# A change to a kernel

A Trainium2 kernel in Tile. Each change is traced through the code before it is run; then its result is given, and at the end why.

## The inputs

From the reference program:

~~~python
kernel_name = 'mk_adaln_d2_jaxref_r8_508d01'
~~~

The reference program's inputs, by name, type and shape:

~~~text
L0_attn_x: float32 [32, 256, 128]
L0_attn_Wq: float32 [128, 128]
L0_attn_bq: float32 [128]
L0_attn_Wk: float32 [128, 128]
L0_attn_bk: float32 [128]
L0_attn_Wv: float32 [128, 128]
L0_attn_bv: float32 [128]
L0_attn_Wo: float32 [128, 128]
L0_attn_bo: float32 [128]
L0_attn_slopes: float32 [16]
L0_ffn_router_weight: float32 [128, 16]
L0_ffn_gate_up_proj: float32 [16, 128, 128]
L0_ffn_gate_up_proj_bias: float32 [16, 128]
L0_ffn_down_proj: float32 [16, 64, 128]
L0_ffn_down_proj_bias: float32 [16, 128]
L0_c: float32 [32, 128]
L0_wmod: float32 [128, 768]
L1_attn_W_query: float32 [16, 128, 8]
L1_attn_W_key: float32 [16, 128, 8]
L1_attn_W_val: float32 [16, 128, 8]
L1_attn_W_out: float32 [16, 8, 128]
L1_ffn_router_w: float32 [16, 128]
L1_ffn_Wg: float32 [16, 128, 64]
L1_ffn_Wu: float32 [16, 128, 64]
L1_ffn_Wd: float32 [16, 64, 128]
L1_ffn_Sg: float32 [128, 256]
L1_ffn_Su: float32 [128, 256]
L1_ffn_Sd: float32 [256, 128]
L1_ffn_shared_gate_w: float32 [128, 1]
L1_c: float32 [32, 128]
L1_wmod: float32 [128, 768]
~~~

## The kernel

This version passes the check below. Parts that the changes do not touch are left out, as marked.

~~~python
import math
from contextlib import ExitStack
import concourse.bass as bass
import concourse.tile as tile
from concourse import mybir
from concourse.masks import make_identity
from concourse._compat import with_exitstack
F32 = mybir.dt.float32
U32 = mybir.dt.uint32
I32 = mybir.dt.int32
AF = mybir.ActivationFunctionType
ALU = mybir.AluOpType
AX = mybir.AxisListType
PSUM = bass.MemoryType.PSUM
B, S, D = 32, 256, 128
H, HD = 16, 8
E, FI, FS = 16, 64, 256
EPS = 1e-5
P = 128
CB = 2
CT = CB * S
NT = CT // P
NCHUNK = B // CB
NQ = S // P
G, J, R = 2, 8, 16
ST, A, W = 4, 2, 32
R_ROW, R_COL = HD, HD + 1
# ... lines 28 to 34 stand in the diff
        self.k = k
        self.first, self.end = GROUPS[k]
        self.l = self.first // NCHUNK
        self.tokens = (self.end - self.first) * CT
        self.stride = self.tokens + P
# ... lines 40 to 49 stand in the diff
@with_exitstack
def two_layers(
    ctx: ExitStack,
    tc: tile.TileContext,
    x: bass.AP,
    cT0: bass.AP,
    cT1: bass.AP,
    wmod0: bass.AP,
    wmod1: bass.AP,
    vecs: bass.AP,
    bv: bass.AP,
    sel: bass.AP,
    wq0: bass.AP,
    wk0: bass.AP,
    wv0: bass.AP,
    wo0: bass.AP,
    wr0: bass.AP,
    wg0: bass.AP,
    wu0: bass.AP,
    wd0: bass.AP,
    bd0: bass.AP,
    wq1: bass.AP,
    wk1: bass.AP,
    wv1: bass.AP,
    wo1: bass.AP,
    wr1: bass.AP,
    wg1: bass.AP,
    wu1: bass.AP,
    wd1: bass.AP,
    sg1: bass.AP,
    su1: bass.AP,
    sd1: bass.AP,
    out: bass.AP,
):
    nc = tc.nc
    scale = 1.0 / math.sqrt(HD)
    et = mybir.EngineType
    const = ctx.enter_context(tc.tile_pool(name="const", bufs=1))
    work = ctx.enter_context(tc.tile_pool(name="work", bufs=2))
    once = ctx.enter_context(tc.tile_pool(name="once", bufs=1))
    small = ctx.enter_context(tc.tile_pool(name="small", bufs=2))
    expp = ctx.enter_context(tc.tile_pool(name="expp", bufs=4))
    psc = ctx.enter_context(tc.tile_pool(name="psc", bufs=1, space=PSUM))
    ppv = ctx.enter_context(tc.tile_pool(name="ppv", bufs=1, space=PSUM))
    mm = ctx.enter_context(tc.tile_pool(name="pmm", bufs=1, space=PSUM))
    pe_ = ctx.enter_context(tc.tile_pool(name="pex", bufs=1, space=PSUM))
# ... lines 96 to 107 stand in the diff
        tc.manual_schedule(engines={et.PE, et.Activation, et.DVE, et.Pool, et.SP})
    )
    early, behind_, late = {}, {}, {}
    def plan(at, where_, f, *args):
        where_.setdefault(at, []).append((f, args))
    def place_for(name, shape):
        return const.tile(shape, F32, tag=name, name=name)
    def loaded(name, src, shape, eng=None):
        t = place_for(name, shape)
        (eng or nc.sync).dma_start(t, src)
        return t
    def loaded_at(step, name, src, shape):
        t = place_for(name, shape)
        plan(step, early, nc.sync.dma_start, t, src)
# ... lines 122 to 126 left out
    cts = [place_for(f"ct{l}", [P, B]) for l in range(2)]
# ... lines 128 to 135 left out
    for c in range(2, NCHUNK):
# ... lines 137 to 139 left out
    plan(-8, early, nc.sync.dma_start, wms[0][:, 2 * D :], wmod0[:, 2 * D :])
    wr = [loaded_at(-5, "wr0", wr0, [P, E])]
    plan(-4, early, nc.sync.dma_start, cts[1], cT1)
    plan(-3, early, nc.sync.dma_start, wms[1], wmod1)
# ... lines 144 to 148 left out
    plan(44, early, nc.sync.dma_start, wr1g[:, :E], wr1)
# ... lines 150 to 153 left out
    ident = const.tile([P, P], F32, tag="ident", name="ident")
    make_identity(nc, ident)
    mhalf = const.tile([P, NT], F32, tag="mhalf", name="mhalf")
    nc.gpsimd.memset(mhalf, -0.5)
    pos = once.tile([P, NT, FI], F32, tag="s", name="pos").rearrange("p q n -> p (q n)")
    nc.gpsimd.iota(pos, [[1, S]], base=0, channel_multiplier=0, allow_small_or_imprecise_dtypes=True)
    iota_e = const.tile([P, NT, E], F32, tag="iota_e", name="iota_e")
    vaug = [
        const.tile([P, NT, G * ST, A, W], F32, tag=f"vaug{i}", name=f"vaug{i}") for i in range(2)
    ]
    mpad = [const.tile([P, G, NQ, J, R], F32, tag=f"mpad{i}", name=f"mpad{i}") for i in range(2)]
    bqs = const.tile([P, G], F32, tag="bqs", name="bqs")
    masks = const.tile([P, A], F32, tag="masks", name="masks")
    kones = const.tile([P, A], F32, tag="kones", name="kones")
    chosen = const.tile([P, NCHUNK, NT, 2], F32, tag="chosen", name="chosen")
    rowed = const.tile([P, NCHUNK, 2, NT], F32, tag="rowed", name="rowed")
    kadd = const.tile([P, G, S], F32, tag="kadd", name="kadd")
    ones = const.tile([P, P], F32, tag="ones", name="ones")
    part = const.tile([P, 1], F32, tag="part", name="part")
    below = const.tile([P, P], F32, tag="below", name="below")
    ebase = {
# ... lines 175 to 181 stand in the diff
    aT = const.tile([FI + 1, NT, P], F32, tag="aT", name="aT")
    def constants_1():
        for i in range(2):
            nc.gpsimd.memset(mpad[i], 0.0)
        nc.vector.tensor_scalar(
            bqs, vec[:, V_BQ : V_BQ + G], scale, vec[:, V_QONE : V_QONE + 1], ALU.mult, ALU.add
        )
        nc.vector.tensor_reduce(
            masks, ident.rearrange("p (j a r) -> p a j r", a=A, r=R), AX.XY, ALU.add
        )
        nc.vector.tensor_scalar(kones, masks, vec[:, V_KONE : V_KONE + 1], None, ALU.mult)
        for g in range(G):
            nc.vector.tensor_scalar(
                kadd[:, g, :], pos, vec[:, V_SK + g : V_SK + g + 1], vec[:, V_BK + g : V_BK + g + 1], ALU.mult, ALU.add
            )
    def constants_2():
        for i in range(2):
            nc.gpsimd.memset(vaug[i], 0.0)
            for a in range(A):
                nc.gpsimd.memset(vaug[i][:, :, :, a, a * R + HD : a * R + HD + 1], 1.0)
    def constants_3():
# ... lines 203 to 211 stand in the diff
        for s_, t in ebase.items():
            nc.vector.tensor_scalar(t, iota_e, float(s_), None, ALU.mult)
        nc.vector.tensor_scalar(upto, pos[:E, :E], part[:E], None, ALU.is_ge)
        nc.vector.tensor_copy(wr1g[:, E : E + 1], vec[:, V_SG : V_SG + 1])
        for g in groups:
            nc.sync.dma_start(hs[g.k][E * g.stride :, :], empty)
    scattered = [[] for _ in groups]
    returned = [[] for _ in groups]
    def apart(ins, group, kept):
        tc.declare_no_dep(ins.ins, group=group, reason="rows of their own")
        tc.add_to_no_dep_group(group, ins.ins)
        kept.append(ins.ins)
    def behind(ins, kept):
        for k in kept:
            tc.add_manual_dep(
                ins.ins,
                k.name,
                mybir.DependencyInfo(mybir.DependencyClass.Sync, mybir.DependencyReason.DATA),
                reason="reads rows of any of them",
            )
    def per_seq(t, i):
        return t[:, i * S : (i + 1) * S]
    def of_seq(t):
        return t.rearrange("p (i n) d -> p i n d", i=CB)
    def wide_row(r):
        return r.unsqueeze(2).to_broadcast([P, CB, NT // CB, D])
    def where(C):
        return divmod(C, NCHUNK)
    def group_of(C):
        return next((g for g in groups if g.first <= C < g.end), None)
    qas, kas, krs, q2s, exs, pvs, cus, ctxs = {}, {}, {}, {}, {}, {}, {}, {}
    xns, hTs, cxs, ps, routes, sts, zts = {}, {}, {}, {}, {}, {}, {}
    gbs, bcs, wogs, hrows, places, slots, yts, cnts = {}, {}, {}, {}, {}, {}, {}, {}
    def unit(t):
        b, w = divmod(t, 4)
        C, w2 = divmod(b, CB * G)
        return C, w2 // G, w2 % G, w // 2, w % 2
    NU = CHUNKS * CB * G * 4
    AHEAD = 10
    other_homes = []
    def bank(n, name):
        return pe_.tile([P, CT], F32, tag=f"e{n}", name=name)
    def single(name):
        if other_homes:
            return bank(other_homes.pop(0), name)
        return mm.tile([P, CT], F32, tag="mm", name=name)
    mods, acts = {}, {}
    def condition(l):
        sig = small.tile([P, B], F32, tag="sig", name=f"sig{l}")
        nc.scalar.activation(sig, cts[l], AF.Tanh, scale=0.5)
        nc.vector.tensor_scalar(sig, sig, 0.5, 0.5, ALU.mult, ALU.add)
        acts[l] = small.tile([P, B], F32, tag="silu", name=f"silu{l}")
        nc.vector.tensor_tensor(acts[l], cts[l], sig, ALU.mult)
    def mod_columns(l, p):
        for k in range(2):
            nc.tensor.matmul(
                p[:, k * B : (k + 1) * B],
# ... lines 269 to 273 left out
    def keep_columns(l, p):
        mods[l] = const.tile([P, 2, B], F32, tag=f"mod{l}", name=f"mod{l}")
        nc.vector.tensor_copy(mods[l].rearrange("p k b -> p (k b)"), p[:, : 2 * B])
        nc.vector.tensor_scalar(mods[l][:, 1, :], mods[l][:, 1, :], 1.0, None, ALU.add)
    def mod_rows(l):
        def pe(p):
            nc.tensor.matmul(p[:B, : 4 * D], acts[l], wms[l][:, 2 * D : 6 * D], start=True, stop=True)
        def others(p):
            r = once.tile([P, NT, P], F32, tag="xT", name=f"r{l}")[:B]
            nc.vector.tensor_copy(r.rearrange("p k d -> p (k d)"), p[:B, : 4 * D])
            nc.vector.tensor_scalar(r[:, 2, :], r[:, 2, :], 1.0, None, ALU.add)
            t = work.tile([P, NT, D], F32, tag="yw", bufs=3, name=f"sgn{l}")[:B]
            for k in (0, 3):
                nc.vector.tensor_scalar(t[:, 0, :], r[:, k, :], 0.0, 2.0, ALU.is_ge, ALU.mult)
                nc.vector.tensor_scalar(t[:, 1, :], r[:, k, :], -1.0, 0.25, ALU.mult, ALU.max)
# ... lines 289 to 325 left out
    def stats(C, ab, n):
# ... lines 327 to 336 left out
        if n == 1:
            ve = small.tile([P, NT], F32, tag=f"ve{ab}", name=f"ve{u}")
            nc.vector.tensor_scalar(ve, mv[:, :, 1], EPS, None, ALU.add)
            sts[C, ab] = ve, mv
    def power(C, ab):
        ve, mv = sts[C, ab]
        rstd = small.tile([P, NT], F32, tag=f"rstd{ab}", name=f"rstd_{ab}{C}")
        nc.gpsimd.tensor_tensor(rstd, ve, mhalf, ALU.pow)
        sts[C, ab] = rstd, mv
    def offset(C, ab):
        rstd, mv = sts[C, ab]
        off = small.tile([P, NT], F32, tag=f"off{ab}", name=f"off_{ab}{C}")
        nc.vector.scalar_tensor_tensor(off, mv[:, :, 0], -1.0, rstd, ALU.mult, ALU.mult)
        sts[C, ab] = off, rstd
    def norm(C, ab, n):
        l, c = where(C)
        u = f"_{ab}{C}"
# ... lines 354 to 364 left out
    def turned(xn, u):
        p = single(f"xnT{u}")
        for t in range(NT):
            nc.tensor.transpose(p[:, t * P : (t + 1) * P], xn(t), ident)
# ... lines 369 to 371 left out
    def mod_a(C):
        l, c = where(C)
        hTs[C] = once.tile([P, CT], F32, tag="hT", name=f"hT_a{C}")
# ... lines 375 to 383 left out
    def fetch_rows(C):
        l, c = where(C)
        bcs[C] = work.tile([P, CB, 3, D], F32, tag="bc", name=f"bc_{C}")
# ... lines 387 to 395 left out
    def add_bias(C):
        l, c = where(C)
        if l == 0:
            nc.vector.tensor_tensor(
                of_seq(xs[c]), of_seq(xs[c]), wide_row(gbs[C]), ALU.add
            )
    def gate_wo(C):
        l, c = where(C)
        wogs[C] = once.tile([P, CB, D], F32, tag="wog", name=f"wog_{C}")
        nc.gpsimd.tensor_tensor(
            wogs[C], wo[l].unsqueeze(1).to_broadcast([P, CB, D]), bcs[C][:, :, 0, :], ALU.mult
        )
    def h_rows(C):
        xn = xns[C, "b"]
        nc.gpsimd.tensor_tensor(of_seq(xn), of_seq(xn), wide_row(bcs[C][:, :, 2, :]), ALU.mult)
        hrows[C] = work.tile([P, NT, 2, HR], F32, tag="hrow", name=f"hrow_{C}")
        nc.gpsimd.tensor_tensor(
            hrows[C][:, :, 0, :D].rearrange("p (i n) d -> p i n d", i=CB),
            of_seq(xn),
            wide_row(bcs[C][:, :, 1, :]),
            ALU.add,
        )
# ... lines 418 to 425 stand in the diff
    def keep_h(C):
        hTs[C, "b"] = (
            once.tile([P, CT], F32, tag="kr", name=f"hT_b{C}")
            if C == LAST - 1
            else work.tile([P, CT], F32, tag="hTb", name=f"hT_b{C}")
        )
        nc.scalar.copy(hTs[C, "b"], ps["tb", C])
    def logits(C):
        l, c = where(C)
        lp = mm.tile([P, NT, E + l], F32, tag="mm", name=f"lp_{C}")
        for t in range(NT):
            nc.tensor.matmul(
                lp[:, t, :], hTs[C, "b"][:, t * P : (t + 1) * P], wr[l], start=True, stop=True
            )
        routes[C] = router(lp, C)
    def route(C):
        if C != LAST:
            next(routes[C])
    everyone = []
    def router(lp, C):
        l, c = where(C)
        u = f"_{C}"
# ... lines 448 to 454 stand in the diff
        if l == 0:
            nc.vector.tensor_copy(val, lp)
            yield
            two(0)
            yield
            two(1)
            two(2)
            yield
            two(3)
            d = small.tile([P, NT, 2], F32, tag="d", name=f"d{u}")
            nc.vector.tensor_tensor(
                d, m8[:, :, 0:2], m8[:, :, 0:1].to_broadcast([P, NT, 2]), ALU.subtract
            )
            top = small.tile([P, NT, 2], F32, tag="top", name=f"top{u}")
            nc.scalar.activation(top, d, AF.Exp)
        else:
            lg = small.tile([P, NT, E + 1], F32, tag="lg", name=f"lg{u}")
            nc.vector.tensor_copy(lg, lp)
            yield
            mx = small.tile([P, NT, 1], F32, tag="mx", name=f"mx{u}")
            nc.vector.tensor_reduce(mx[:, :, 0], lg[:, :, :E], AX.X, ALU.max)
            df = small.tile([P, NT, E], F32, tag="df", name=f"df{u}")
            nc.vector.tensor_tensor(df, lg[:, :, :E], mx.to_broadcast([P, NT, E]), ALU.subtract)
            ex = small.tile([P, NT, E], F32, tag="exr", name=f"exr{u}")
            nc.scalar.activation(ex, df, AF.Exp)
            zt = small.tile([P, NT, 1], F32, tag="zt", name=f"zt{u}")
            nc.scalar.activation(zt, lg[:, :, E : E + 1], AF.Tanh, scale=0.5)
            yield
            zts[C] = small.tile([P, NT, 1], F32, tag="z", bufs=4, name=f"z{u}")
            nc.vector.tensor_scalar(zts[C], zt, 1.0, 0.25, ALU.add, ALU.mult)
            sm = small.tile([P, NT, 1], F32, tag="sm", name=f"sm{u}")
            nc.vector.tensor_reduce(sm[:, :, 0], ex, AX.X, ALU.add)
            nc.vector.reciprocal(sm, sm)
            nc.vector.tensor_tensor(val, ex, sm.to_broadcast([P, NT, E]), ALU.mult)
            two(0)
            yield
# ... lines 491 to 494 left out
        nc.vector.tensor_copy(ix, i8[:, :, 0:2])
        yield
        rs = small.tile([P, NT, 1], F32, tag="rs", name=f"rs{u}")
        nc.vector.tensor_tensor(rs, top[:, :, 0:1], top[:, :, 1:2], ALU.add)
        nc.vector.reciprocal(rs, rs)
        nc.vector.scalar_tensor_tensor(
            hrows[C][:, :, :, H_W], top[:, :, 0:2], 0.5, rs.to_broadcast([P, NT, 2]), ALU.mult, ALU.mult
        )
        oh = small.tile([P, 2, NT, E], F32, tag="oh", name=f"oh{u}")
        for n in range(2):
            nc.vector.tensor_tensor(
                oh[:, n], iota_e, ix[:, :, n : n + 1].to_broadcast([P, NT, E]), ALU.is_equal
            )
        yield
        both = small.tile([P, NT, E], F32, tag="both", name=f"both{u}")
        if C == LAST:
            every = small.tile([P, NT, E], F32, tag="at", name=f"every{u}")
            for n, to in enumerate((every, both)):
                nc.vector.tensor_tensor(
                    to,
                    oh[:, n],
                    hrows[C][:, :, n, H_W : H_W + 1].to_broadcast([P, NT, E]),
                    ALU.mult,
                )
            nc.vector.tensor_tensor(every, every, both, ALU.add)
            everyone.append(every)
            yield
            return
        nc.gpsimd.tensor_tensor(both, oh[:, 0], oh[:, 1], ALU.add)
        cnt = small.tile([P, NT + 1, E], F32, tag="cnt", bufs=3, name=f"cnt{u}")
        if C == group_of(C).first:
# ... lines 526 to 528 left out
        for t in range(NT):
            nc.gpsimd.tensor_tensor(cnt[:, t + 1, :], cnt[:, t, :], both[:, t, :], ALU.add)
        cnts[C] = cnt
        places[C] = oh, both
        yield
    def rank(C):
        if C == LAST:
            return
        rk = mm.tile([P, NT, E], F32, tag="mm", name=f"rk_{C}")
        oh, both = places[C]
        nc.tensor.matmul(rk, below, both, start=True, stop=False)
        nc.tensor.matmul(rk, ones, cnts[C][:, :NT, :], start=False, stop=True)
        ps["rk", C] = rk
    def slot_1(C):
        if C == LAST:
            return
        at = small.tile([P, NT, E], F32, tag="at", name=f"at_{C}")
        nc.vector.tensor_tensor(at, ps["rk", C], ebase[group_of(C).stride], ALU.add)
        oh, _ = places[C]
        nc.gpsimd.tensor_tensor(oh, oh, at.unsqueeze(1).to_broadcast([P, 2, NT, E]), ALU.mult)
    def slot_2(C):
        if C == LAST:
# ... lines 551 to 557 stand in the diff
    def scatter(C, n):
        if C == LAST:
            return
        t, k = divmod(n, 2)
        g = group_of(C)
        ins = nc.gpsimd.indirect_dma_start(
            out=hs[g.k],
            out_offset=bass.IndirectOffsetOnAxis(ap=slots[C][:, k, t : t + 1], axis=0),
            in_=hrows[C][:, t, k, :],
            in_offset=None,
            bounds_check=g.rows - 1,
            oob_is_err=False,
        )
        apart(ins, f"scatter{g.k}", scattered[g.k])
    def gate_rows(C, tag="yg"):
        l, c = where(C)
        gr = once.tile([P, CB, D], F32, tag=tag, name=f"yg{C}")
        nc.sync.dma_start(
            gr, rows[l][c * CB : (c + 1) * CB, 5 * D : 6 * D].partition_broadcast(P)
        )
# ... lines 578 to 592 stand in the diff
            oh,
            oh,
            shifts[group_of(C).k].unsqueeze(1).unsqueeze(1).to_broadcast([P, 2, NT, E]),
            ALU.mult,
        )
# ... lines 598 to 656 stand in the diff
    def proj_q(C, g):
        l, c = where(C)
        ps["q", C, g] = single(f"qp_{C}_{g}")
        nc.tensor.matmul(
            ps["q", C, g], wq[l][:, g * P : (g + 1) * P], hTs[C], start=True, stop=True
        )
    def keep_q(C, g):
        l, c = where(C)
        if g == 0:
            qas[C] = work.tile([P, G, CT], F32, tag="qa", name=f"qa_{C}")
        to, of = qas[C][:, g, :], ps["q", C, g]
        if l == 0:
            nc.scalar.activation(to, of, AF.Identity, bias=bqs[:, g : g + 1], scale=scale)
        else:
            nc.scalar.mul(to, of, scale)
    def proj_k(C, g):
        l, c = where(C)
        ps["k", C, g] = single(f"kp_{C}_{g}")
# ... lines 675 to 677 left out
    def mask_k(C, g, of):
        for a in range(A):
# ... lines 680 to 686 left out
    def keep_k(C, g):
        l, c = where(C)
        if g == 0:
            kas[C] = work.tile([P, A, G, CT], F32, tag="ka", name=f"ka_{C}")
        of = ps["k", C, g]
# ... lines 692 to 694 left out
        krs[C, g] = once.tile([P, CT], F32, tag="kr", name=f"kr_{C}_{g}")
        nc.vector.tensor_tensor(
            krs[C, g].rearrange("p (i s) -> p i s", i=CB),
            of.rearrange("p (i s) -> p i s", i=CB),
            kadd[:, g : g + 1, :].to_broadcast([P, CB, S]),
            ALU.add,
        )
    def keep_k2(C, g):
        if where(C)[0] == 0:
            mask_k(C, g, krs[C, g])
    def proj_v(C):
        l, c = where(C)
# ... lines 707 to 712 left out
    def keep_v(C):
        for a in range(A):
            nc.scalar.copy(
                vaug[C % 2][:, :, :, a, a * R : a * R + HD],
                ps["v", C].rearrange("p t (g a d) -> p t g a d", a=A, d=HD)[:, :, :, a, :],
            )
    def copy_pv(C, i):
        cus[C, i] = once.tile([P, G, S], F32, tag="cu", name=f"cu_{C}_{i}")
        nc.scalar.copy(cus[C, i], pvs[C, i])
    def turn_pv(C, i):
        tp = mm.tile([P, NQ * G * J, R], F32, tag="mm", name=f"tp_{C}_{i}")
        for n in range(NQ):
            for g in range(G):
                m = (n * G + g) * J
                nc.tensor.transpose(
                    tp[:, m : m + J, :].rearrange("p j r -> p (j r)"),
                    cus[C, i][:, g, n * P : (n + 1) * P],
                    ident,
# ... lines 731 to 837 left out
        C = t // 16 + dc
# ... lines 839 to 843 left out
        C, i, s, a, half = unit(t)
# ... lines 845 to 867 left out
    def weigh_parts(t):
        C, i, s, a, half = unit(t)
# ... lines 870 to 883 left out
        def after():
            ex = expp.tile([P, 2, NQ * S], F32, tag="ex", name=f"ex_{t}")
# ... lines 886 to 888 left out
    def values(t, n):
        C, i, s, a, _ = unit(t)
        if s == 0 and a == 0 and n == 0:
            pvs[C, i] = ppv.tile([P, G, S], F32, tag="pv", name=f"pv_{C}_{i}")
        for j in range(ST):
            ex = exs[t if j < 2 else t - 1]
            nc.tensor.matmul(
                pvs[C, i][j * W : (j + 1) * W, s, :],
                vaug[C % 2][:, i * NQ + n, s * ST + j, a, :],
                ex[:, j % 2, n * S : (n + 1) * S],
# ... lines 899 to 901 left out
    def held(t, engine, top):
        return nc.values_load_multi_w_load_instructions(
# ... lines 904 to 907 left out
            skip_runtime_bounds_check_because="made on the chip from counts of tokens, within these bounds for any counts",
# ... lines 909 to 928 left out
    def table_jobs(g):
        k = g.k
        tn = g.tiles
        begins = once.tile([1, E], I32, tag="begins", name=f"begins{k}")
        nn = once.tile([E, 1], F32, tag="nn", name=f"nn{k}")
        nt = once.tile([E, 1], F32, tag="nt", name=f"nt{k}")
        end = once.tile([E, 1], F32, tag="end", name=f"end{k}")
        rest = once.tile([E, 1], F32, tag="rest", name=f"rest{k}")
        used = once.tile([E, TILES], F32, tag="used", name=f"used{k}")
        shift = once.tile([E, 1], F32, tag="shift1", name=f"shift_{k}")
        wide_shift = once.tile([E, P], F32, tag="wshift", name=f"wshift{k}")
        row = once.tile([1, TILES], F32, tag="row", name=f"row{k}")
        table = small.tile([1, 2, TILES], I32, tag="table", name=f"table{k}")
        def count(p):
            last = cnts[g.end - 1][:, NT, :]
            nc.tensor.matmul(p[:E, 0:1], last, ones[:, 0:1], start=True, stop=True)
            nc.tensor.matmul(p[:1, P : P + E], ones[:, 0:1], last, start=True, stop=True)
        def counted(p):
            nc.vector.tensor_tensor(begins, p[:1, P : P + E], ebase[g.stride][:1, 0, :], ALU.add)
            nc.vector.tensor_copy(nn, p[:E, 0:1])
            nc.vector.tensor_scalar(used[:, :tn], tile0[:, :tn], nn, None, ALU.is_lt)
            nc.vector.tensor_reduce(nt, used[:, :tn], AX.X, ALU.add)
            nc.vector.tensor_scalar(nt, nt, float(P), None, ALU.mult)
            for n in range(E):
                for v in held(begins[:, n : n + 1], et.SP, g.rows - P):
                    apart(
                        nc.sync.dma_start(hs[k][bass.ds(v, P), :], empty), f"scatter{k}", scattered[k]
                    )
        def add_up(p):
            nc.tensor.matmul(p[:E, 0:1], upto, nt, start=True, stop=True)
        def added_up(p):
# ... lines 960 to 975 stand in the diff
            )
            nc.vector.tensor_tensor(row[:, :tn], p[:1, tn : 2 * tn], tile0[:1, :tn], ALU.add)
            nc.vector.tensor_scalar(
# ... lines 979 to 989 stand in the diff
            (f"look{k}", look_up, looked_up),
        ]
    hl, es, bgs, xTs, gus, acs, yps, yws, pst, mids = {}, {}, {}, {}, {}, {}, {}, {}, {}, {}
    def load(g, b):
        k = g.k
        hl[k, b] = work.tile([P, NT, HR], F32, tag="hl", bufs=5, name=f"hl{k}_{b}")
        for q, v in enumerate(held(tables[k][:, 1, b * NT : (b + 1) * NT], et.SP, g.rows - P)):
            ins = nc.sync.dma_start(hl[k, b][:, q, :], hs[k][bass.ds(v, P), :])
            if b == 0 and q == 0:
                behind(ins, scattered[k])
    def load_bias(g, b):
        k = g.k
        if g.l == 0:
            bgs[k, b] = once.tile([1, NT, 2 * FI], F32, tag="bg", name=f"bg{k}_{b}")
            flat = bgt.rearrange("e n i -> (e n i)").rearrange("(o f) -> o f", o=1)
            for q, v in enumerate(held(tables[k][:, 0, b * NT : (b + 1) * NT], et.SP, (E - 1) * P)):
                nc.sync.dma_start(bgs[k, b][:, q, :], flat[:, bass.ds(v, P)])
    def turn(g, b):
        k = g.k
        es[k, b] = held(tables[k][:, 0, b * NT : (b + 1) * NT], et.PE, (E - 1) * P)
        p = bank("a", f"t{k}_{b}").rearrange("p (q n) -> p q n", q=NT)
        for q in range(NT):
            nc.tensor.transpose(p[:, q, :], hl[k, b][:, q, :D], ident)
        pst[k, b] = p
    def keep_turned(g, b):
        k = g.k
        xTs[k, b] = once.tile([P, NT, P], F32, tag="xT", name=f"xT{k}_{b}")
        nc.scalar.copy(xTs[k, b], pst[k, b])
    def up(g, b):
        k = g.k
        p = bank("a", f"gu{k}_{b}")
        gus[k, b] = p.rearrange("p (q n) -> p q n", q=NT)
        if g.l == 0:
            nc.tensor.matmul(
                p, ones[:1, :], bgs[k, b].rearrange("o q n -> o (q n)"), start=True, stop=False
            )
        for q in range(NT):
            nc.tensor.matmul(
                gus[k, b][:, q, :],
                xTs[k, b][:, q, :],
                weights[g.l][0][:, bass.ds(es[k, b][q], P)],
# ... lines 1031 to 1033 left out
    def act_1(g, b):
        k = g.k
        gate, upv = gus[k, b][:, :, :FI], gus[k, b][:, :, FI:]
        s = once.tile([P, NT, FI], F32, tag="s", name=f"s{k}_{b}")
        a_ = once.tile([P, NT, FI], F32, tag="a", name=f"a{k}_{b}")
        acs[k, b] = a_
        if g.l == 0:
            g1 = once.tile([P, NT, FI], F32, tag="g1", name=f"g1{k}_{b}")
# ... lines 1042 to 1044 left out
        else:
            nc.scalar.activation(s, gate, AF.Tanh, scale=0.5)
            nc.vector.scalar_tensor_tensor(a_, s, 1.0, gate, ALU.add, ALU.mult)
            nc.vector.tensor_tensor(a_, upv, a_, ALU.mult)
# ... lines 1049 to 1052 left out
    def act_2(g, b):
        if g.l == 0:
            k = g.k
            s, g1 = mids[k, b]
            nc.vector.scalar_tensor_tensor(g1, s, 1.0, g1, ALU.add, ALU.mult)
            nc.vector.scalar_tensor_tensor(acs[k, b], acs[k, b], 1.0, g1, ALU.add, ALU.mult)
    def turn_act(g, b):
        k = g.k
        p = bank("b", f"aT{k}_{b}").rearrange("p (q n) -> p q n", q=NT)
        for q in range(NT):
            nc.tensor.transpose(p[:FI, q, :], acs[k, b][:, q, :], ident)
# ... lines 1064 to 1066 left out
    def down(g, b):
        k = g.k
        kk = FI + 1 - g.l
        yps[k, b] = bank("b", f"y{k}_{b}").rearrange("p (q n) -> p q n", q=NT)
        for q in range(NT):
            nc.tensor.matmul(
                yps[k, b][:, q, :],
                aT[:kk, q, :],
                weights[g.l][1][:kk, bass.ds(es[k, b][q], P)],
                start=True,
                stop=True,
            )
    def weigh(g, b):
        k = g.k
        yws[k, b] = work.tile([P, NT, D], F32, tag="yw", bufs=3, name=f"yw{k}_{b}")
# ... lines 1082 to 1100 stand in the diff
            ys[k][b * CT : (b + 1) * CT, :].rearrange("(q p) d -> p q d", p=P), yws[k, b]
        )
        returned[k].append(ins.ins)
    sums, dn_ps, dn_as, dn_aT, dn_pt = [], {}, {}, {}, {}
    UNITS = [(t, part) for t in range(NT) for part in (0, 1, 2)]
    def pairs_weights():
        t = work.tile([P, G, CT], F32, tag="qa", name="wpairs")
        t = t.rearrange("p g (q d) -> p (g q) d", d=D)
        nc.sync.dma_start(t, wd1.rearrange("p (q d) -> p q d", d=D))
        sums.append(t)
    def dense_gates():
        sums.append(gate_rows(LAST, "gb"))
        sums.append(ppv.tile([P, G, S], F32, tag="pv", name="ysum").rearrange("p g (t d) -> p (g t) d", d=D))
    def dense_up(n):
        t, part = UNITS[n]
        dn_ps[n] = p = pair(n % 2, f"du{n}")
        hT = hTs[LAST, "b"][:, t * P : (t + 1) * P]
        if part < 2:
            for q in range(2):
                at = (2 * part + q) * CT
                nc.tensor.matmul(
                    p[:, q, :], hT, weights[1][0][:, at : at + CT], start=True, stop=True
# ... lines 1123 to 1126 left out
    def dense_act(n):
        t, part = UNITS[n]
        p = dn_ps[n]
        s = once.tile([P, G, S], F32, tag="cu", name=f"ds{n}").rearrange("p g s -> p (g s)")
        a_ = work.tile([P, G, S], F32, tag="q2", name=f"da{n}").rearrange("p g s -> p (g s)")
        dn_as[n] = a_
        if part < 2:
# ... lines 1134 to 1136 left out
            w = everyone[0][:, t, 8 * part : 8 * part + 8].unsqueeze(2).to_broadcast([P, 8, FI])
        else:
            gate, upv = p[:, 0, :FS], p[:, 0, FS:]
            s, a_ = s[:, :FS], a_[:, :FS]
            w = zts[LAST][:, t, :].to_broadcast([P, FS])
        nc.scalar.activation(s, gate, AF.Tanh, scale=0.5)
        nc.vector.scalar_tensor_tensor(a_, s, 1.0, gate, ALU.add, ALU.mult)
        nc.vector.tensor_tensor(a_, upv, a_, ALU.mult)
        nc.vector.tensor_tensor(a_, a_, w, ALU.mult)
    def dense_turn(n):
        m = 4 if UNITS[n][1] < 2 else 2
        dn_pt[n] = single(f"dt{n}")
        for q in range(m):
            nc.tensor.transpose(
                dn_pt[n][:, q * P : (q + 1) * P], dn_as[n][:, q * P : (q + 1) * P], ident
            )
    def dense_keep(n):
        m = 4 if UNITS[n][1] < 2 else 2
        dn_aT[n] = once.tile([P, CT], F32, tag=("ctxT", "hT")[n % 2], name=f"dT{n}")
# ... lines 1156 to 1168 left out
    def dense_add(t):
        l, c = where(LAST)
        y = work.tile([P, NT, D], F32, tag="yw", bufs=3, name=f"dy{t}")[:, 0, :]
        nc.vector.tensor_tensor(y, sums[2][:, t, :], sums[1][:, t * CB // NT, :], ALU.mult)
        nc.vector.tensor_tensor(xs[c][:, t, :], y, xs[c][:, t, :], ALU.add)
        i, n = divmod(t, NT // CB)
        nc.sync.dma_start(out[c * CB + i, n * P : (n + 1) * P, :], xs[c][:, t, :])
    sas, sgr = {}, {}
    def shared_jobs(C):
        l, c = where(C)
        hT = hTs[C, "b"]
        def gate_job(n):
            def pe(p):
                nc.tensor.matmul(p, sg[:, n * P : (n + 1) * P], hT, start=True, stop=True)
            def others(p):
                sas[C, n] = a_ = work.tile([P, CT], F32, tag="sa", name=f"sa{C}_{n}")
                nc.scalar.activation(a_, p, AF.Tanh, scale=0.5)
                nc.vector.scalar_tensor_tensor(a_, a_, 1.0, p, ALU.add, ALU.mult)
            return (f"sg{C}_{n}", pe, others)
        def up_job(n):
            def pe(p):
                nc.tensor.matmul(p, su[:, n * P : (n + 1) * P], hT, start=True, stop=True)
            def others(p):
                nc.vector.tensor_tensor(sas[C, n], p, sas[C, n], ALU.mult)
# ... lines 1193 to 1198 left out
            return (f"su{C}_{n}", pe, others)
# ... lines 1200 to 1210 left out
        def down_others(p):
            so = p.rearrange("p (t d) -> p t d", t=NT)
            o = work.tile([P, NT, D], F32, tag="sa", name=f"so_{C}")
            for t in range(NT):
                nc.vector.scalar_tensor_tensor(
                    o[:, t, :],
                    so[:, t, :],
                    zts[C][:, t, :],
                    sgr[C][:, t * CB // NT, :],
                    ALU.mult,
                    ALU.mult,
                )
            return lambda: nc.vector.tensor_tensor(xs[c], o, xs[c], ALU.add)
        return [gate_job(0), up_job(0), gate_job(1), up_job(1), (f"so{C}", down_pe, down_others)]
# ... lines 1225 to 1237 stand in the diff
                s0 = base + 2 * b
                plan(s0 - (3 if b else 2), early, load, g, b)
                back, end_ = 3, 5
            plan(s0 - 1, early, load_bias, g, b)
            plan(s0, late, turn, g, b)
            plan(s0 + 1, early, keep_turned, g, b)
            plan(s0 + 1, late, up, g, b)
            plan(s0 + 2, early, act_1, g, b)
            plan(s0 + 2, behind_, act_1b, g, b)
            plan(s0 + back, early, act_2, g, b)
            plan(s0 + back, late, turn_act, g, b)
# ... lines 1249 to 1260 stand in the diff
    plan(20, early, fetch_weights, 0)
    plan(last_of_0 + 1, early, fetch_weights, 1)
    def store(C):
        nc.sync.dma_start(
# ... lines 1265 to 1283 stand in the diff
    for n in range(len(UNITS) + 2):
        if n >= 2:
            plan(D0 + n, late, dense_down, n - 2)
            if UNITS[n - 2][1] == 2:
                plan(D0 + n + 1, early, dense_add, UNITS[n - 2][0])
        if n < len(UNITS):
            plan(D0 + n, late, dense_up, n)
            plan(D0 + n + 1, early, dense_act, n)
        if 1 <= n <= len(UNITS):
            plan(D0 + n, late, dense_turn, n - 1)
            plan(D0 + n + 1, early, dense_keep, n - 1)
    END = max(END, D0 + len(UNITS) + 4)
    for at, n in ((D0, 1), (D0 + 1, 4)):
        early.setdefault(at, [])[:0] = [(lambda: [next(routes[LAST]) for _ in range(n_)], ()) for n_ in (n,)]
    plan(D0, behind_, lambda: next(routes[LAST]))
    jobs = []
# ... lines 1300 to 1325 left out
    plan(-1, behind_, before_bias)
    plan(1, behind_, constants_3)
    plan(2, behind_, condition, 1)
    jobs.extend(
# ... lines 1330 to 1341 left out
    for t in range(-AHEAD, END):
        place = t % 16
        m2, after2 = weigh_parts(t) if 0 <= t < NU else ([], None)
# ... lines 1345 to 1351 left out
        else:
            m1, after1 = maxima_parts(t + AHEAD) if t + AHEAD < NU else ([], None)
# ... lines 1354 to 1360 left out
        for f, args in early.get(t, ()):
# ... lines 1362 to 1373 left out
        for stage in on_others_late.get(place, ()):
            if t < 0 and stage[0] is offset and t // 16 + stage[1] == 1:
                continue
            do(t, *stage)
        for f, args in behind_.get(t, ()):
            f(*args)
        if 2 <= t <= NU + 1:
            values(t // 2 * 2 - 1, t % 2)
        if place in on_pe and not (t < 0 and on_pe[place][0] is proj_v):
            do(t, *on_pe[place])
        for g in groups:
            if t == 16 * (g.end + 1) + 1:
                jobs[:0] = table_jobs(g)
        if place == 12 and NCHUNK <= t // 16 - 1 < LAST:
# ... lines 1388 to 1394 stand in the diff
                name, pe, others = jobs.pop(0)
                p = pair((t + n) % 2, name)[:, 0, :] if t >= NU else bank("a", name)
                pe(p)
                after_job.append((others, p))
    assert not jobs and not after_job
def _laid_out(d):
    import numpy as np
    f = {k: np.asarray(v) for k, v in d.items()}
    c = np.ascontiguousarray
    def heads(w):
        o = np.zeros((w.shape[0], G, J, R), np.float32)
        o[..., :HD] = w.reshape(w.shape[0], G, J, HD)
        return o.reshape(w.shape[0], G * P)
    def rows(v):
        return heads(v[None]).reshape(G, P).T
    def at(r, v):
# ... lines 1411 to 1420 left out
    vec[:, V_SQ : V_SQ + G] = at(R_ROW, f["L0_attn_slopes"])
    vec[:, V_SK : V_SK + G] = at(R_COL, f["L0_attn_slopes"])
    vec[:, V_KONE] = at(R_ROW, np.float32(1))[:, 0]
    vec[:, V_QONE] = at(R_COL, np.float32(1))[:, 0]
# ... lines 1425 to 1464 left out
def kernel(**inputs):
# ... lines 1466 to 1471 left out
    for name, a in _laid_out(inputs).items():
        arrays[f"in_{name}_dram"] = a
        args[name] = nc.dram_tensor(
            f"in_{name}_dram", a.shape, _mybir.dt.from_np(a.dtype), kind="ExternalInput"
        ).ap()
    args["out"] = nc.dram_tensor("out_0_dram", (B, S, D), F32, kind="ExternalOutput").ap()
# ... lines 1478 to 1481 left out
~~~

## The check

Each version is built for the chip and then run in the instruction-level simulator with its race detector on. The run must end, and the outputs must be finite and agree with the reference within bounds. A version can fail by a data race, a semaphore race, a deadlock, NaN or inf, wrong values, a read of memory that it has not written, or a refusal by the build. The simulator fills memory that was never written with NaN and refuses most reads of bytes that still belong to an earlier tile. Tile gives a tile its slot at its first write; tiles of one tag take their slots in the order in which the code first writes them, while other ready work may be reordered; a deadlock over slots is found when the kernel is built. The race detector takes semaphore waits and drains, with what follows from them, as order. Queue order serves between TensorE's matmuls and transposes, except in the row-tile case below; on another engine it does not order a compute instruction's write after an earlier compute instruction's read, whatever the distance. It also counts as data races, when nothing orders them, two engines on one PSUM bank and 32-partition quadrant, reads included; two matmuls from different row tiles of one tiling mode into one bank and quadrant; and two Pool instructions in which different Q7 cores both read or both write the same 16 partitions, the cores being counted from each operand's start partition. A wait on an engine's compute instruction covers its earlier compute instructions. Most reads of SBUF or PSUM bytes last written under another tensor's name are refused, padding included.

## Change 1, to the kernel above

~~~diff
--- before.py
+++ after.py
@@ -28,7 +28,7 @@
 NPAIR = E // 2
 ALPHA, LIMIT = 1.702, 7.0
 CHUNKS = 2 * NCHUNK
-GROUPS = ((0, 8), (8, 16), (16, 24), (24, 29), (29, 31))
+GROUPS = ((0, 8), (8, 16), (16, 23), (23, 27), (27, 31))
 LAST = CHUNKS - 1
 class Group:
     def __init__(self, k):
@@ -40,10 +40,8 @@
         self.rows = E * self.stride + P
         self.tiles = 2 * self.tokens // P + E
         self.batches = self.tiles // NT
-        self.gathered = self.l == 0
-HR = D + 2
-H_W, H_ID = D, D + 1
-NOWHERE = 4 * B * S
+HR = D + 1
+H_W = D
 TILES = 2 * 8 * CT // P + E
 V_BQ, V_BK, V_SQ, V_SK, V_KONE, V_QONE, V_BO, V_BG, V_BU, V_SG = 0, 2, 4, 6, 8, 9, 10, 11, 19, 27
 NVEC = 28
@@ -96,12 +94,7 @@
     dram = ctx.enter_context(tc.tile_pool(name="dram", bufs=1, space=bass.MemoryType.DRAM))
     groups = [Group(k) for k in range(len(GROUPS))]
     hs = [dram.tile([g.rows, HR], F32, tag=f"hs{g.k}", name=f"hs{g.k}") for g in groups]
-    ys = [
-        dram.tile(
-            [P * g.tiles if g.gathered else 2 * g.tokens, D], F32, tag=f"ys{g.k}", name=f"ys{g.k}"
-        )
-        for g in groups
-    ]
+    ys = [dram.tile([P * g.tiles, D], F32, tag=f"ys{g.k}", name=f"ys{g.k}") for g in groups]
     rows = [dram.tile([B, 7 * D], F32, tag=f"rows{l}", name=f"rows{l}") for l in range(2)]
     bgt = dram.tile([E, 2, FI], F32, tag="bgt", name="bgt")
     ctx.enter_context(
@@ -175,7 +168,6 @@
         s_: const.tile([P, NT, E], F32, tag=f"ebase{s_}", name=f"ebase{s_}")
         for s_ in sorted({g.stride for g in groups})
     }
-    ids = const.tile([P, TILES // 2, 2], U32, tag="ids", name="ids")
     empty = const.tile([P, HR], F32, tag="empty", name="empty")
     tile0 = const.tile([E, TILES], F32, tag="tile0", name="tile0")
     upto = const.tile([E, E], F32, tag="upto", name="upto")
@@ -203,9 +195,7 @@
         nc.gpsimd.iota(part, [[0, 1]], base=0, channel_multiplier=1, allow_small_or_imprecise_dtypes=True)
         nc.gpsimd.memset(ones, 1.0)
         nc.gpsimd.iota(iota_e, [[0, NT], [1, E]], base=0, channel_multiplier=0, allow_small_or_imprecise_dtypes=True)
-        nc.gpsimd.iota(ids, [[2 * P, TILES // 2], [1, 2]], base=0, channel_multiplier=2)
         nc.gpsimd.memset(empty, 0.0)
-        nc.gpsimd.iota(empty.bitcast(U32)[:, H_ID:], [[0, 1]], base=NOWHERE, channel_multiplier=0)
         nc.gpsimd.iota(tile0, [[P, TILES]], base=0, channel_multiplier=0, allow_small_or_imprecise_dtypes=True)
         nc.gpsimd.memset(aT[FI : FI + 1], 2.0)
         nc.vector.tensor_scalar(below, pos[:, :P], part, None, ALU.is_gt)
@@ -418,8 +408,6 @@
     def h_twice(C):
         if C == LAST:
             return
-        at = (C - group_of(C).first) * NT
-        nc.vector.tensor_copy(hrows[C].bitcast(U32)[:, :, :, H_ID], ids[:, at : at + NT, :])
         nc.scalar.copy(hrows[C][:, :, 1, :D], hrows[C][:, :, 0, :D])
     def turn_b(C):
         ps["tb", C] = turned(lambda t: hrows[C][:, t, 0, :D], f"_b{C}")
@@ -448,7 +436,7 @@
         val = small.tile([P, NT, E], F32, tag="val", name=f"val{u}")
         m8 = small.tile([P, NT, 8], F32, tag="m8", name=f"m8{u}")
         i8 = small.tile([P, NT, 8], U32, tag="i8", name=f"i8{u}")
-        ix = chosen[:, c] if l == 0 else small.tile([P, NT, 2], F32, tag="ix", name=f"ix{u}")
+        ix = chosen[:, c]
         def two(t):
             nc.vector.max(m8[:, t, :], val[:, t, :])
             nc.vector.max_index(i8[:, t, :], m8[:, t, :], val[:, t, :])
@@ -551,7 +539,7 @@
             return
         oh, _ = places[C]
         l, c = where(C)
-        sf = rowed[:, c] if l == 0 else small.tile([P, 2, NT], F32, tag="sf", name=f"sf_{C}")
+        sf = rowed[:, c]
         nc.vector.tensor_reduce(sf, oh, AX.X, ALU.add)
         slots[C] = small.tile([P, 2, NT], U32, tag="slot", name=f"slot_{C}")
         nc.vector.tensor_copy(slots[C], sf)
@@ -578,15 +566,16 @@
         return gr
     shifts, gslots = {}, {}
     def y_slots(X):
-        C = X - NCHUNK
-        if C < 0:
-            return
+        if X >= NCHUNK:
+            find_slots(X - NCHUNK)
+    def find_slots(C):
+        l, c = where(C)
         oh = small.tile([P, 2, NT, E], F32, tag="oh2", bufs=1, name=f"oh2_{C}")
         for n in range(2):
             nc.vector.tensor_tensor(
                 oh[:, n],
                 iota_e,
-                chosen[:, C, :, n : n + 1].to_broadcast([P, NT, E]),
+                chosen[:, c, :, n : n + 1].to_broadcast([P, NT, E]),
                 ALU.is_equal,
             )
         nc.vector.tensor_tensor(
@@ -598,59 +587,38 @@
         sh = small.tile([P, 2, NT], F32, tag="sh", name=f"sh_{C}")
         nc.vector.tensor_reduce(sh, oh, AX.X, ALU.add)
         gslots[C] = small.tile([P, 2, NT], U32, tag="gslot", name=f"gslot_{C}")
-        nc.vector.tensor_tensor(gslots[C], sh, rowed[:, C], ALU.add)
-    def y_gather(X, k):
-        C = X - NCHUNK
-        if C < 0:
-            return
+        nc.vector.tensor_tensor(gslots[C], sh, rowed[:, c], ALU.add)
+    def gather(C, n):
         g = group_of(C)
-        if k == 0:
-            yts[C] = work.tile([P, NT, D], F32, tag="y", name=f"yt{C}"), gate_rows(C)
-        for t in range(NT):
-            ins = nc.gpsimd.indirect_dma_start(
-                out=yts[C][0][:, t, :],
-                out_offset=None,
-                in_=ys[g.k],
-                in_offset=bass.IndirectOffsetOnAxis(ap=gslots[C][:, k, t : t + 1], axis=0),
-                compute_op=ALU.add if k else ALU.bypass,
-            )
-            if k == 0 and t == 0:
-                behind(ins, returned[g.k])
-            yield
-    def y_fetch(C):
-        g = group_of(C)
-        r0 = 2 * (C - g.first) * CT
-        if g is groups[-1]:
-            y = work.tile([P, A, G, CT], F32, tag="ka", name=f"yt{C}").rearrange(
-                "p a g (t d) -> (a g) p t d", d=D
-            )[:2]
-        else:
-            y = [work.tile([P, NT, D], F32, tag="y", name=f"yt{C}_{k}") for k in range(2)]
-        for k in range(2):
-            ins = nc.sync.dma_start(
-                y[k],
-                ys[g.k][r0 : r0 + 2 * CT, :].rearrange("(t p k) d -> k p t d", p=P, k=2)[k],
-            )
-            if k == 0:
-                behind(ins, returned[g.k])
-        yts[C] = y[0], gate_rows(C, "wog" if C == LAST - 1 else "yg"), y[1]
-    def y_summed(C):
-        y, gr, y1 = yts[C]
-        eng = nc.vector if C >= GROUPS[-2][0] else nc.gpsimd
-        eng.tensor_tensor(y, y, y1, ALU.add)
+        k, t = divmod(n, NT)
+        if n == 0:
+            yts[C] = work.tile([P, NT, D], F32, tag="y", name=f"yt{C}")
+        ins = nc.gpsimd.indirect_dma_start(
+            out=yts[C][:, t, :],
+            out_offset=None,
+            in_=ys[g.k],
+            in_offset=bass.IndirectOffsetOnAxis(ap=gslots[C][:, k, t : t + 1], axis=0),
+            compute_op=ALU.add if k else ALU.bypass,
+        )
+        if n == 0:
+            behind(ins, returned[g.k])
+    def y_gate(C):
+        yts[C] = yts[C], gate_rows(C)
     def y_added(C):
         l, c = where(C)
-        y, gr = yts[C][:2]
+        y, gr = yts[C]
         nc.vector.tensor_tensor(of_seq(y), of_seq(y), wide_row(gr), ALU.mult)
         nc.vector.tensor_tensor(xs[c], y, xs[c], ALU.add)
-    gathers = {}
     def y_load(X, n):
         if X < NCHUNK:
             return
+        for m in range(2):
+            gather(X - NCHUNK, 2 * n + m)
         if n == 0:
-            gathers[X] = [y_gather(X, k) for k in range(2)]
-        for _ in range(2):
-            next(gathers[X][n // 2])
+            y_gate_ahead[X - NCHUNK] = gate_rows(X - NCHUNK)
+        if n == 3:
+            yts[X - NCHUNK] = yts[X - NCHUNK], y_gate_ahead[X - NCHUNK]
+    y_gate_ahead = {}
     def y_add(X):
         if X >= NCHUNK:
             y_added(X - NCHUNK)
@@ -960,16 +928,14 @@
             nc.vector.tensor_copy(end, p[:E, 0:1])
             nc.vector.tensor_scalar(rest, nt, -1.0, float(g.stride), ALU.mult, ALU.add)
             nc.vector.tensor_scalar(used[:, :tn], tile0[:, :tn], end, None, ALU.is_ge)
-            if g.gathered:
-                nc.vector.tensor_tensor(shift, end, nt, ALU.subtract)
-                nc.vector.tensor_scalar(wide_shift, ones[:E, :], shift, None, ALU.mult)
+            nc.vector.tensor_tensor(shift, end, nt, ALU.subtract)
+            nc.vector.tensor_scalar(wide_shift, ones[:E, :], shift, None, ALU.mult)
         def look_up(p):
             nc.tensor.matmul(p[:1, 0:tn], ones[:E, 0:1], used[:, :tn], start=True, stop=True)
             nc.tensor.matmul(p[:1, tn : 2 * tn], rest, used[:, :tn], start=True, stop=True)
-            if g.gathered:
-                nc.tensor.matmul(
-                    p[:, 2 * tn : 2 * tn + E], wide_shift, ident[:E, :E], start=True, stop=True
-                )
+            nc.tensor.matmul(
+                p[:, 2 * tn : 2 * tn + E], wide_shift, ident[:E, :E], start=True, stop=True
+            )
         def looked_up(p):
             nc.vector.tensor_scalar(
                 table[:, 0, :tn], p[:1, 0:tn], float(E - 1), float(P), ALU.min, ALU.mult
@@ -979,11 +945,10 @@
                 table[:, 1, :tn], row[:, :tn], float(E * g.stride), None, ALU.min
             )
             tables[k] = table
-            if g.gathered:
-                shifts[k] = small.tile([P, E], F32, tag="shift", name=f"shift{k}")
-                nc.vector.tensor_tensor(
-                    shifts[k], p[:, 2 * tn : 2 * tn + E], ebase[g.stride][:, 0, :], ALU.subtract
-                )
+            shifts[k] = small.tile([P, E], F32, tag="shift", bufs=3, name=f"shift{k}")
+            nc.vector.tensor_tensor(
+                shifts[k], p[:, 2 * tn : 2 * tn + E], ebase[g.stride][:, 0, :], ALU.subtract
+            )
         return [
             (f"count{k}", count, counted),
             (f"add{k}", add_up, added_up),
@@ -1082,19 +1047,6 @@
         nc.vector.tensor_tensor(
             yws[k, b], yps[k, b], hl[k, b][:, :, H_W : H_W + 1].to_broadcast([P, NT, D]), ALU.mult
         )
-    def give(g, b, q):
-        k = g.k
-        ins = nc.gpsimd.indirect_dma_start(
-            out=ys[k],
-            out_offset=bass.IndirectOffsetOnAxis(
-                ap=hl[k, b].bitcast(U32)[:, q, H_ID : H_ID + 1], axis=0
-            ),
-            in_=yws[k, b][:, q, :],
-            in_offset=None,
-            bounds_check=2 * g.tokens - 1,
-            oob_is_err=False,
-        )
-        apart(ins, f"give{k}", returned[k])
     def put(g, b):
         k = g.k
         ins = nc.sync.dma_start(
@@ -1225,13 +1177,13 @@
     done, starts = {}, {}
     free_from = 0
     for g in groups:
-        base = max(16 * (g.end + 1) + (11 if g.k < 3 else 12), free_from)
-        if g.k < 3:
+        base = max(16 * (g.end + 1) + (11 if g is not groups[-1] else 12), free_from)
+        if g is not groups[-1]:
             base += (1 - base) % 3
         starts[g.k] = base
         for b in range(g.batches):
-            if g.k < 3:
-                s0 = base + 3 * (b + b // 3 if g.k == 2 else b)
+            if g is not groups[-1]:
+                s0 = base + 3 * b
                 plan(s0 - (5 if b else 2), early, load, g, b)
                 back, end_ = 4, 6
             else:
@@ -1249,12 +1201,9 @@
             plan(s0 + back + 1, early, keep_act, g, b)
             plan(s0 + back + 1, late, down, g, b)
             plan(s0 + end_, early, weigh, g, b)
-            if g.gathered:
-                plan(s0 + end_, behind_, put, g, b)
-            for q in range(0 if g.gathered else NT):
-                plan(s0 + end_ + ((0, 1, 1, 2) if g.k < 3 else (0, 0, 1, 1))[q], behind_, give, g, b, q)
+            plan(s0 + end_, behind_, put, g, b)
         free_from = s0 + 3
-        done[g.k] = s0 + (6 if g.gathered else 8)
+        done[g.k] = s0 + end_
         if g.l == 0:
             assert done[g.k] < 16 * (g.first + NCHUNK - 3) + 13, (g.k, done[g.k])
     last_of_0 = max(done[g.k] for g in groups if g.l == 0)
@@ -1265,19 +1214,27 @@
             out[(C - NCHUNK) * CB : (C - NCHUNK + 1) * CB].rearrange("b (t p) f -> p (b t) f", p=P),
             xs[C - NCHUNK],
         )
+    ROOM = (2, 2, 2, 2, 1, 1, 1, 1, 1, 1, 0, 2, 2, 2, 2, 2)
+    END_ROOM = (2, 2, 2, 1, 0, 0, 0, 0, 0, 1, 0, 1)
     END = 0
-    out_from = 0
+    at, left = 0, 0
     for g in groups:
         if g.l == 0:
             continue
-        out_from = max(out_from, done[g.k] + 1)
+        if at < done[g.k] + 2:
+            at, left = done[g.k] + 2, 0
         for C in range(g.first, g.end):
-            plan(out_from, behind_, y_fetch, C)
-            plan(out_from + 2, behind_, y_summed, C)
-            plan(out_from + 2 if C >= GROUPS[-2][0] else out_from + 3, behind_, y_added, C)
-            plan(out_from + 3 if C >= GROUPS[-2][0] else out_from + 4, behind_, store, C)
-            END = max(END, out_from + 5)
-            out_from += 1 if g is groups[-1] else 3 if C >= GROUPS[-2][0] else 4
+            plan(at, behind_, find_slots, C)
+            for n in range(8):
+                while left == 0:
+                    at += 1
+                    left = ROOM[at % 16] if at < NU else (END_ROOM[at - NU] if at < NU + 12 else 3)
+                left -= 1
+                plan(at, behind_, gather, C, n)
+            plan(at, behind_, y_gate, C)
+            plan(at + 1, behind_, y_added, C)
+            plan(at + 2, early, store, C)
+            END = max(END, at + 3)
     plan(16 * LAST + 2, early, pairs_weights)
     D0 = 16 * (LAST + 1) + 13
     plan(D0 - 1, behind_, dense_gates)
@@ -1388,7 +1345,7 @@
             jobs.extend(shared_jobs(t // 16 - 1))
         for f, args in late.get(t, ()):
             f(*args)
-        if t >= 0 and jobs and (t >= NU or (t < starts[3] and t % 3 == 0)):
+        if t >= 0 and jobs and (t >= NU or t % 3 == 0):
             for n in range(2 if t >= NU else 1):
                 if n == 1 and not (jobs and name[:2] == "sg" and jobs[0][0][:2] == "su"):
                     break
~~~

### Trace

1. Hunks in diff order.
   - `GROUPS` goes from sizes 8,8,8,5,2 to 8,8,7,4,4. `gathered`, `H_ID` and `NOWHERE` go, and `HR` is 129.
   - Every `ys` is `[P * g.tiles, D]`. `ids` and the id column of `empty` and `hrows` go.
   - Router `ix` is always `chosen[:, c]`, and `sf` is always `rowed[:, c]`.
   - `find_slots(C)` serves both layers. `gather(C, n)` uses tags "gslot" and "y"; `y_gate` and `y_load` use "yg".
   - The shift matmul and `shifts[k]` now exist for all groups, with tag "shift" at bufs=3.
   - `give` goes and `put` serves all groups. Spacing is 3 for k=0..3 and 2 for k=4.
   - Layer-1 output moves from `y_fetch` to Pool gathers paced by `ROOM` and `END_ROOM`.
   - The job gate loses `t < starts[3]`.

2. Sizes. Seven chunks are 3584 tokens, so tiles = 56+16 = 72 and batches = 18. Four chunks give 48 tiles and 12 batches. `TILES` is 80 and covers all. The strides are 4224, 3712 and 2176, three `ebase` keys as before (4224, 2688, 1152). The shift matmul needs 2*72+16 = 160 columns, inside one bank. SBUF loses `ids` and gains one 64-byte shift slot, so no space question arises.

3. Group times, by hand.
   - k=0: base 155→157, last s0 = 157+57 = 214, done 220. The assert wants < 16*13+13 = 221 and holds.
   - k=1: base 283, last s0 340, done 346 < 349.
   - k=2: 395→397, last s0 397+51 = 448, done 454, free 451.
   - k=3: 459→460, last s0 493, done 499.
   - k=4: 524, last s0 546, done 551.

4. Do jobs collide with group 3 in bank "a", now that the gate is gone? For k=3, s0 ≡ 1 mod 3: `turn` at 1, `up` at 2, and `act_1` and `act_1b` at 0, ahead of the late job slot at t%3==0. The base alignment `base += (1 - base) % 3` closes it. From t=512 jobs use `pair(...)`, so k=4 is apart.

5. Are tables ready? k=2 jobs are inserted at 385 and run at 387, 390 and 393; the first load is at 395. k=3 is inserted at 449 and runs at 450, 453 and 456; its load is at 458. k=4 is inserted at 513 and loads at 522. Good. `table` has two slots: k=4's comes after k=2's last load.

6. Is a shift slot retaken too soon? shift3 (about 457) follows shift0, whose readers are layer-0 chunks 0..7 for X up to 23, long past. shift4 (after 513) follows shift1, whose readers end with X=31, before NU. Three slots suffice.

7. `chosen[:, c]` in layer 1: router(C) overwrites chunk c's layer-0 indices. `y_slots(C)` reads them before that, since `y_add(C)` must precede C's own normalisation. The layer-1 write stays until `find_slots(C)`. `rowed` is the same. Values hold.

8. Shared expert before store: C=22's jobs enter at t = 16*23+12 = 380, five of them at one per three steps. Even with table jobs ahead they end before C=22's store. At C=26 (t=444) the three table jobs delay them to about 468, and that store is after 501. The `hTb` tile with two slots outlives this backlog: C=28's jobs run to about 498 and hT_b30 is due around chunk 31's end. No fault there.

9. Gather plan for group 2. `at` = 456. C=16: `find_slots` 456; gather 0 at 457 (place 9, room 1); 458 has 0; 459 takes 1,2; 460 takes 3,4; 461 takes 5,6; 462 takes 7, leaving 1. `y_gate(16)` is planned at 462 and `y_added(16)` at 463. C=17: gather 0 also at 462, last at 466, `y_gate` 466, `y_added` 467. C=18: last gather 472, added 473. The last chunk of the tail uses room 3 after NU+12, and the `END_ROOM` index stays below 12.

10. Who else holds "yg"? `gate_rows` takes `once.tile(..., tag="yg")`, bufs=1. Layer 0's `y_load(X, 0)` calls `gate_rows(X - NCHUNK)` and the tile lives until `y_add(X)` reads it in `y_added`. So does a layer-0 "yg" lifetime cross a layer-1 one? The stage tables that place `y_load` and `y_add` are left out. The assert that `done[g.k] < 16 * (g.first + NCHUNK - 3) + 13` bounds the first gather of X = g.first+16 to not before place 13 of chunk X-3. For X=31 that is 16*28+13 = 461. k=0 meets the bound with one step to spare, which suggests that the bound is the real time of the first gather.

11. Follow that. If `y_load(31, 0)` stands at 461 or 462, its "yg" takes the single slot ahead of `y_gate(16)`, which is a `behind_` entry at 462. The remaining `y_load` calls come at later stages, then `y_add(31)`. The gate DMA of C=16 needs the slot, which is free only after `y_add(31)` on DVE. `y_added(16)` at 463 needs that gate DMA and stands on DVE ahead of `y_add(31)`. The kernel's `tc.manual_schedule` lists all five engines, VectorE among them, and keeps each in the order written, so neither moves: a cycle. In the previous code, group 2 finished at 412+75+8 = 495, so its `y_fetch` calls began at 496, after layer-0 work on X=31 that must precede the maxima at 16*31-10 = 486. The crossing is new.

12. Could "y" (work, two slots) do the same? At 462 yt16 is live until 463, yt17 is first written at 462, and X=31's yt may be live from 461. That would make a third holder. yt17's gather would block Pool until `y_added(16)`, itself held by the gate. This points the same way. "gslot" has one live tile per layer at a time, so two slots can serve.

13. Would a later placement escape? If `y_load(31, 0)` stood after 463 and its `y_add` before the next `y_gate` (466, 472 or 478), "yg" would never cross. The printed lines do not exclude it, so the finding is probable and not certain.

14. Remaining places. `put` writes all rows of `ys` under one name, and `behind(ins, returned[g.k])` orders the first gather after them. k=1 gathers add onto the same yt bytes and are ordered by Tile's tracking, as the DMA page's wait on the earlier DMA requires. Indirect reads stay inside `P * g.tiles` rows. The operands are SBUF and DRAM, which Pool's queue may use.

15. Weighing: sizes, banks, tables, shifts and values close. The riskiest new use is the single "yg" slot, shared by layer-1 gates from 462 and the layer-0 gate of X=31 from about 461. The likely first failure is a slot cycle found when the kernel is built; a pass remains if the unseen stages put X=31 in a gap.

Verdict before the run: it deadlocks (chance of passing: 42 in 100).

### Result

The version deadlocked.

~~~text
DeadlockException: Deadlock detected!
Tile yg16_19753 (needed by I-19754, InstDMACopy from kernel.py::563) is waiting for a slot of tag 'yg' of pool 'once' (bufs=1); all of that tag's slots are held by yg15_19696.
Tile yt17_19763 (needed by I-19766, InstDMACopy from kernel.py::596) is waiting for a slot of tag 'y' of pool 'work' (bufs=2); all of that tag's slots are held by yt15_19689, yt16_19489.
Tile s1_475_19906 (needed by I-19907, InstMatmult from kernel.py::1313) is waiting for a slot of tag 'sc1' of pool 'psc' (bufs=1); all of that tag's slots are held by s1_474_19836.
If the tiles on a line above must be live at the same time, raise bufs= for their tag or give some of them another tag.
  line 1435, in kernel: with _tile.TileContext(nc) as tc:
~~~

## Trying a fix

Steps 11 and 12 found it: `yg16` waits for the one "yg" slot, held by `yg15` of X=31, and `yt17` for "y", held by `yt15` and `yt16`; `s1_475` likely queues behind. Layer-1 gathers need slots apart: "g1" and "bg" serve layer 0 alone in the printed code.

~~~diff
--- before.py
+++ after.py
@@ -593,5 +593,8 @@
         k, t = divmod(n, NT)
         if n == 0:
-            yts[C] = work.tile([P, NT, D], F32, tag="y", name=f"yt{C}")
+            lent = C >= NCHUNK and C % 2 == 0
+            yts[C] = (once if lent else work).tile(
+                [P, NT, D], F32, tag="bg" if lent else "y", name=f"yt{C}"
+            )
         ins = nc.gpsimd.indirect_dma_start(
             out=yts[C][:, t, :],
@@ -604,5 +607,5 @@
             behind(ins, returned[g.k])
     def y_gate(C):
-        yts[C] = yts[C], gate_rows(C)
+        yts[C] = yts[C], gate_rows(C, "g1")
     def y_added(C):
         l, c = where(C)
@@ -966,5 +969,5 @@
         k = g.k
         if g.l == 0:
-            bgs[k, b] = once.tile([1, NT, 2 * FI], F32, tag="bg", name=f"bg{k}_{b}")
+            bgs[k, b] = once.tile([P, NT, 2 * FI], F32, tag="bg", name=f"bg{k}_{b}")[:1]
             flat = bgt.rearrange("e n i -> (e n i)").rearrange("(o f) -> o f", o=1)
             for q, v in enumerate(held(tables[k][:, 0, b * NT : (b + 1) * NT], et.SP, (E - 1) * P)):
~~~

The gate fits "g1" at 1024 bytes per partition and the even chunks' `yt` fits "bg" at 2048, so no slot is added. Layer-0 use ends by 346, before 457. `yt15` and `yt17` then share "y", while `yt18` takes "bg" after `y_added(16)`. Remaining risks are a left-out user of either tag and a later fault in the new gather schedule that this cycle hid, perhaps near the tail. A pass is more likely than not. Chance of passing: 77 in 100.

The patched version passed the check.

The pass confirms that the plan builds and runs with layer 1's gates under "g1" and its even chunks' tiles under "bg"; the patched version was not run on a chip. It cures the fault and takes back no part of the change. The three edits ran together, so neither the need for the "bg" move nor that for the `[:1]` slice is proven alone. That left-out lines leave both tags free was a guess.

## Why change 1 failed

The rule, from the check's terms and the message, is that a tile whose tag has all its slots held waits for a release, and that tiles of a tag are first written in code order. If the release of every one of those slots comes behind the waiting instruction's own consumer, on an engine that keeps its order, none ever arrives. The earlier kernel was protected because its output fetches began at 496, after the layer-0 work on X=31, which had to precede the maxima at 486.

On a chip. The build stops while the instructions are being ordered, so no program exists and nothing reaches a chip.

The trace in hindsight. Steps 10 to 12 decided it, and the recounted numbers of steps 3, 9 and 11 hold (454, 456, 462, 463, 466, 472, 495). Two steps are false in part. Step 10 says that k=0 meets the bound "with one step to spare", but with `<` against 221 the value 220 is the largest allowed, so none is spare. Step 8 counts `hT_b30` as the next user of "hTb", but `keep_h` puts the tile of `C == LAST - 1` under "kr"; the slot of `hT_b28` goes to the later `hT_b31`, so the step's conclusion stands. The real time of `y_load(31, 0)` rested on left-out stage tables and was inferred from the assert. The place of `y_add(31)` behind `y_added(16)` on VectorE rests on the same left-out lines. The result settles step 13's doubt: the layer-0 tile was already holding the slot. The `sc1` wait was not foreseen; it is likely a consequence, since the patched version passed without any edit to that tag.

To carry over. When a new plan moves users of a shared tag to earlier steps, list the last release by the old users of each such tag, whatever its `bufs`, and compare it with the first write of the new ones, along with the written order on the engine that releases them.
